# Rework of the FFN kernel's PSUM bank plan, the h hi/lo split, the weight-scale reduction and the order of the down-projection tail

A Trainium2 kernel in raw Bass, reviewed for correctness before it was run.

## The reference

~~~python
import numpy as np
import jax
import jax.numpy as jnp
def _softmax(x, axis=-1):
    return jax.nn.softmax(x, axis=axis)
def _gelu(x):
    return jax.nn.gelu(x, approximate=True)
def _silu(x):
    return jax.nn.silu(x)
def _sigmoid(x):
    return jax.nn.sigmoid(x)
def _layernorm(x, axis=-1, eps=1e-05):
    m = jnp.mean(x, axis=axis, keepdims=True)
    v = jnp.var(x, axis=axis, keepdims=True)
    return (x - m) / jnp.sqrt(v + eps)
def _scatter_add(tgt, idx, src, axis=0):
    return tgt.at[idx].add(src)
def _segment_sum(src, seg, n):
    return jax.ops.segment_sum(src, seg, n)
kernel_name = 'mk_adaln_ffn_d1_seqx_r8_3069ba'
def setup_inputs(seed: int=0):
    np.random.seed(seed)
    _w = jnp.asarray
    def _rec_inputs():
        import jax
        import jax.numpy as jnp
        _rk = jax.random.key(seed)
        x = -8.015e-05 + 0.9999 * jax.random.normal(jax.random.fold_in(_rk, 1), (32, 32, 256), jnp.float32)
        _lenS = 32 - jax.random.randint(jax.random.fold_in(_rk, 7), (32,), 0, max(1, 32 // 4) + 1, jnp.int32)
        _lenS2 = 32 - jax.random.randint(jax.random.fold_in(_rk, 8), (32,), 0, max(1, 32 // 4) + 1, jnp.int32)
        cond_1024 = 0.00191187 + 0.999416 * jax.random.normal(jax.random.fold_in(_rk, 11), (32, 128), jnp.float32)
        return (x, cond_1024)
    x, cond_1024 = _rec_inputs()
    def _L0_cond_setup():
        import jax, jax.numpy as jnp
        import numpy as np
        B, N, V_DIM, Q_DIM = (32, 100, 256, 128)
        key = jax.random.key(seed)
        k1, k2, k3, k4 = jax.random.split(key, 4)
        v = jax.random.normal(k1, (B, N, V_DIM), dtype=jnp.float32)
        q = jax.random.normal(k2, (B, Q_DIM), dtype=jnp.float32)
        W3 = jax.random.normal(k3, (Q_DIM, V_DIM), dtype=jnp.float32) * (1.0 / np.sqrt(Q_DIM))
        b3 = jnp.zeros((V_DIM,), dtype=jnp.float32)
        W2 = jax.random.normal(k4, (V_DIM, V_DIM), dtype=jnp.float32) * (1.0 / np.sqrt(V_DIM))
        b2 = jnp.zeros((V_DIM,), dtype=jnp.float32)
        return {'v': v, 'q': q, 'W3': W3, 'b3': b3, 'W2': W2, 'b2': b2}
    _L0_cond_all = _L0_cond_setup()
    _L0_cond_in = {k: v for k, v in _L0_cond_all.items() if k in ('W3', 'b3', 'W2', 'b2')}
    del _L0_cond_all
    def _L0_ffn_setup():
        import jax, jax.numpy as jnp
        import numpy as np
        D_MODEL = 256
        D_EXPERT = 1024
        EPS = 1e-08
        def ternary_quant(w):
            scale = jnp.mean(jnp.abs(w)) + EPS
            q = jnp.clip(jnp.round(w / scale), -1.0, 1.0) * scale
            return w + jax.lax.stop_gradient(q - w)
        key = jax.random.key(seed)
        k_x, k_up, k_gate, k_down = jax.random.split(key, 4)
        std_in = 1.0 / np.sqrt(D_MODEL)
        std_exp = 1.0 / np.sqrt(D_EXPERT)
        return {'x': jax.random.normal(k_x, (4, 256, D_MODEL), dtype=jnp.float32), 'W_up': jax.random.normal(k_up, (D_EXPERT, D_MODEL), dtype=jnp.float32) * std_in, 'W_gate': jax.random.normal(k_gate, (D_EXPERT, D_MODEL), dtype=jnp.float32) * std_in, 'W_down': jax.random.normal(k_down, (D_MODEL, D_EXPERT), dtype=jnp.float32) * std_exp}
    _L0_ffn_all = _L0_ffn_setup()
    _L0_ffn_in = {k: v for k, v in _L0_ffn_all.items() if k in ('W_up', 'W_gate', 'W_down')}
    del _L0_ffn_all
    return {'x': x, 'cond_1024': cond_1024, 'L0_cond_W3': _L0_cond_in['W3'], 'L0_cond_b3': _L0_cond_in['b3'], 'L0_cond_W2': _L0_cond_in['W2'], 'L0_cond_b2': _L0_cond_in['b2'], 'L0_ffn_W_up': _L0_ffn_in['W_up'], 'L0_ffn_W_gate': _L0_ffn_in['W_gate'], 'L0_ffn_W_down': _L0_ffn_in['W_down']}
def reference(x, cond_1024, L0_cond_W3, L0_cond_b3, L0_cond_W2, L0_cond_b2, L0_ffn_W_up, L0_ffn_W_gate, L0_ffn_W_down):
    import jax
    import jax.numpy as jnp
    def _L0_cond_ref(v, q, W3, b3, W2, b2):
        import jax, jax.numpy as jnp
        import numpy as np
        B, N, V_DIM, Q_DIM = (32, 100, 256, 128)
        q_emb = jax.nn.relu(q @ W3 + b3)
        n = v.shape[1]
        v_sum = jnp.sum(v, axis=1, keepdims=True)
        x = (n * v + v_sum) * q_emb[:, None, :]
        return jax.nn.relu(x @ W2 + b2)
    def _L0_ffn_ref(x, W_up, W_gate, W_down):
        import jax, jax.numpy as jnp
        import numpy as np
        D_MODEL = 256
        D_EXPERT = 1024
        EPS = 1e-08
        def ternary_quant(w):
            scale = jnp.mean(jnp.abs(w)) + EPS
            q = jnp.clip(jnp.round(w / scale), -1.0, 1.0) * scale
            return w + jax.lax.stop_gradient(q - w)
        wu = ternary_quant(W_up)
        wg = ternary_quant(W_gate)
        wd = ternary_quant(W_down)
        up = jnp.einsum('bsd,ed->bse', x, wu)
        gate = jnp.einsum('bsd,ed->bse', x, wg)
        hidden = jax.nn.silu(up) * gate
        return jnp.einsum('bse,de->bsd', hidden, wd)
    x = x + _L0_ffn_ref(_L0_cond_ref(x, cond_1024, L0_cond_W3, L0_cond_b3, L0_cond_W2, L0_cond_b2), L0_ffn_W_up, L0_ffn_W_gate, L0_ffn_W_down)
    return x
_drawn_inputs = setup_inputs
def setup_inputs(seed=0):
    import zlib
    import numpy as np
    out = dict(_drawn_inputs(seed))
    spreads = {'L0_cond_b3': (0.0, 0.1), 'L0_cond_b2': (0.0, 0.8)}
    factors = {}
    for name, (base, spread) in spreads.items():
        noise = np.random.default_rng([zlib.crc32(name.encode()), seed]).standard_normal(out[name].shape)
        drawn = base * np.exp(spread * noise) if base else spread * noise
        out[name] = jnp.asarray(drawn.astype(out[name].dtype))
    for name, factor in factors.items():
        out[name] = (out[name] * factor).astype(out[name].dtype)
    return out
~~~

## The kernel before

This version passed the check below.

~~~python
import concourse.bass as bass
from concourse import mybir
from contextlib import ExitStack
def adaln_ffn_kernel(nc: bass.Bass, x_t: bass.AP, small: bass.AP, w2: bass.AP,
                     w_up: bass.AP, w_gate: bass.AP, w_down: bass.AP, out: bass.AP):
    f32, f32r, bf16 = mybir.dt.float32, mybir.dt.float32r, mybir.dt.bfloat16
    ALU, ACT, AX = mybir.AluOpType, mybir.ActivationFunctionType, mybir.AxisListType
    P = 128
    NB, NTOK = small.shape[1] - 2 * P - 4, 32
    NQ, DT, QT = x_t.shape[1:]
    BQ = QT // NTOK
    ET = w_up.shape[1]
    HT = 2 * QT
    STEPS = 2 * ET
    LAG = 3
    RING = 8
    NW = ET * DT * P
    NCH = 4
    CT = ET // NCH
    COUNT = float(P * NW)
    EPS = 1e-8
    WB = 4
    UP, GATE, DOWN = range(3)
    HALVES = [[0, 1], [2, 3]]
    w_dram = [w_up, w_gate, w_down]
    ctx = ExitStack()
    with ctx:
        def sb(name, shape, dt):
            return ctx.enter_context(nc.sbuf_tensor(name, shape, dt))
        def sem(name):
            return ctx.enter_context(nc.semaphore(name))
        sm = sb("sm", list(small.shape), f32)
        w3_sb = sm[:, 0:2 * P]
        cond_sb = sm[:, 2 * P:2 * P + NB]
        b3_sb = sm[:, 2 * P + NB:2 * P + NB + 2]
        b2_sb = sm[:, 2 * P + NB + 2:2 * P + NB + 4]
        w2_sb = sb("w2_sb", [P, DT, DT * P], f32)
        x_sb = sb("x_sb", [P, NQ, DT, QT], f32)
        w_sb = [sb(f"w_sb{m}", [P, ET, DT, P], f32) for m in range(3)]
        neg = sb("neg", [P, 2, CT, DT, P], bf16)
        tern = [sb(f"tern{m}", [P, ET, DT, P], f32r) for m in range(3)]
        ones = sb("ones", [P, P], f32)
        warm = sb("warm", [P, HT], bf16)
        w_abs = sb("w_abs", [P, 2, ET, DT, P], f32)
        w_sgn = sb("w_sgn", [P, 2, ET, DT, P], bf16)
        silu_warm = sb("silu_warm", [P, 1], f32)
        abs_sum = sb("abs_sum", [P, 3, NCH], f32)
        thr = sb("thr", [P, 3, 2], f32)
        scale = sb("scale", [P, 3], f32)
        q_emb = sb("q_emb", [P, DT, NB], f32)
        v_sum = sb("v_sum", [P, DT, NB], f32)
        xc = sb("xc", [P, NQ, DT, QT], f32)
        h = sb("h", [P, DT, NQ, QT], f32)
        h_hi = sb("h_hi", [P, DT, NQ, QT], f32r)
        h_lo = sb("h_lo", [P, DT, NQ, QT], f32r)
        hid = sb("hid", [P, STEPS, HT], f32)
        hid_hi = sb("hid_hi", [P, RING, HT], f32r)
        hid_lo = sb("hid_lo", [P, RING, HT], f32r)
        y_sb = sb("y_sb", [P, NQ, DT, QT], f32)
        bank = [ctx.enter_context(nc.psum_tensor(f"bank{i}", [P, HT], f32)) for i in range(8)]
        Q_BANK, SUM_BANK, WARM_BANK = 6, 7, 5
        w2_bank = [[0, 1], [2, 3], [4, 5], [4, 5]]
        y_bank = [[4, 5], [6, 7]]
        s_small, s_w2, s_out = sem("s_small"), sem("s_w2"), sem("s_out")
        s_x = [sem(f"s_x{q}") for q in range(NQ)]
        s_w = [[sem(f"s_w{m}_{c}") for c in range(NCH)] for m in range(3)]
        s_const = sem("s_const")
        s_q = sem("s_q")
        s_qemb = sem("s_qemb")
        s_vsum = sem("s_vsum")
        s_xs = sem("s_xs")
        s_xc = sem("s_xc")
        s_hp = sem("s_hp")
        s_h = sem("s_h")
        s_hhi = sem("s_hhi")
        s_hlo = sem("s_hlo")
        s_abs = sem("s_abs")
        s_sum = sem("s_sum")
        s_thr = sem("s_thr")
        s_neg = sem("s_neg")
        s_tern = sem("s_tern")
        s_up = sem("s_up")
        s_silu = sem("s_silu")
        s_gate = sem("s_gate")
        s_hid = sem("s_hid")
        s_hihi = sem("s_hihi")
        s_hilo = sem("s_hilo")
        s_sgn = sem("s_sgn")
        s_down = sem("s_down")
        s_y = sem("s_y")
        s_fin = sem("s_fin")
        block = ctx.enter_context(nc.Block())
        def chunk(t, c):
            return t[:, c * CT:(c + 1) * CT, :, :]
        def half(t, hf):
            return t[:, 2 * hf:2 * hf + 2, :, :]
        @block.sync
        def _(sp):
            sp.dma_start(sm[:], small).then_inc(s_small, 16)
            sp.dma_start(x_sb[:, 0], x_t[:, 0]).then_inc(s_x[0], 16)
            sp.dma_start(w2_sb[:], w2).then_inc(s_w2, 16)
            sp.dma_start(x_sb[:, 1], x_t[:, 1]).then_inc(s_x[1], 16)
            for c in range(NCH):
                sp.dma_start(chunk(w_sb[UP], c), chunk(w_up, c)).then_inc(s_w[UP][c], 16)
            for q in range(2, NQ):
                sp.dma_start(x_sb[:, q], x_t[:, q]).then_inc(s_x[q], 16)
            for m in (GATE, DOWN):
                for c in range(NCH):
                    sp.dma_start(chunk(w_sb[m], c), chunk(w_dram[m], c)).then_inc(s_w[m][c], 16)
            n = 0
            for hf in range(2):
                for d in range(DT):
                    n += 1
                    sp.wait_ge(s_fin, n)
                    sp.dma_start(half(out, hf)[:, :, d], half(y_sb, hf)[:, :, d]).then_inc(s_out, 16)
            sp.wait_ge(s_out, 16 * n)
        @block.gpsimd
        def _(pool):
            nc.gpsimd.memset(warm[:], 0.0)
            nc.gpsimd.memset(ones[:], 1.0).then_inc(s_const, 1)
            for m in (GATE, DOWN):
                for c in range(NCH):
                    pool.wait_ge(s_w[m][c], 16)
                    nc.gpsimd.tensor_scalar(chunk(w_sgn[:, m - 1], c), chunk(w_sb[m], c), 0.0, -0.5,
                                            ALU.is_ge, ALU.add).then_inc(s_sgn, 1)
        @block.scalar
        def _(act):
            def abs_chunks(m, cs):
                for c in cs:
                    act.wait_ge(s_w[m][c], 16)
                    nc.scalar.activation(chunk(w_abs[:, m - 1] if m else tern[m], c), chunk(w_sb[m], c), ACT.Abs,
                                         accum_out=abs_sum[:, m, c:c + 1]).then_inc(s_abs, 1)
            def h_quarter(q):
                for d in range(DT):
                    act.wait_ge(s_hp, DT * q + d + 1)
                    ps = bank[w2_bank[q][d]][:, 0:QT]
                    nc.scalar.activation(h[:, d, q], ps, ACT.Relu, bias=b2_sb[:, d:d + 1]).then_inc(s_h, 1)
            def silu(i):
                act.wait_ge(s_up, i + 1)
                nc.scalar.activation(hid[:, i], bank[i % WB][:, :], ACT.Silu,
                                     scale=scale[:, UP:UP + 1]).then_inc(s_silu, 1)
            act.wait_ge(s_const, 1)
            nc.scalar.activation(silu_warm[:], warm[:, 0:1], ACT.Silu)
            abs_chunks(UP, range(NCH))
            act.wait_ge(s_small, 16)
            h_quarter(0)
            h_quarter(1)
            act.wait_ge(s_thr, 1)
            abs_chunks(GATE, [0, 1, 2])
            for i in range(4):
                silu(i)
            h_quarter(2)
            silu(4)
            abs_chunks(GATE, [3])
            silu(5)
            h_quarter(3)
            silu(6)
            silu(7)
            for i in range(ET, STEPS):
                silu(i)
                if i - ET < NCH:
                    abs_chunks(DOWN, [i - ET])
            for i in range(STEPS):
                act.wait_ge(s_hid, i + 1)
                if i >= RING:
                    act.wait_ge(s_down, i - RING + 1)
                nc.scalar.activation(hid_hi[:, i % RING], hid[:, i], ACT.Copy).then_inc(s_hihi, 1)
        @block.vector
        def _(dve):
            def x_quarter(q):
                bs = slice(BQ * q, BQ * (q + 1))
                dve.wait_ge(s_x[q], 16)
                xv = x_sb[:, q].rearrange("p d (b n) -> p d b n", n=NTOK)
                nc.vector.tensor_reduce(v_sum[:, :, bs], xv, AX.X, ALU.add).then_inc(s_vsum, 1)
                dve.wait_ge(s_vsum, q + 1)
                for d in range(DT):
                    last = nc.vector.scalar_tensor_tensor(
                        out=xc[:, q, d].rearrange("p (b n) -> p b n", n=NTOK), in0=xv[:, d], scalar=float(NTOK),
                        in1=v_sum[:, d, bs].unsqueeze(2).to_broadcast([P, BQ, NTOK]), op0=ALU.mult, op1=ALU.add)
                last.then_inc(s_xs, 1)
                if q == 0:
                    query_embedding()
                dve.wait_ge(s_xs, q + 1)
                nc.vector.tensor_tensor(
                    xc[:, q].rearrange("p d (b n) -> p d b n", n=NTOK),
                    xc[:, q].rearrange("p d (b n) -> p d b n", n=NTOK),
                    q_emb[:, :, bs].unsqueeze(3).to_broadcast([P, DT, BQ, NTOK]), ALU.mult).then_inc(s_xc, 1)
            def split_h(q):
                dve.wait_ge(s_h, DT * (q + 1))
                nc.vector.tensor_copy(h_hi[:, :, q], h[:, :, q]).then_inc(s_hhi, 1)
                dve.wait_ge(s_hhi, q + 1)
                nc.vector.tensor_tensor(h_lo[:, :, q], h[:, :, q], h_hi[:, :, q].bitcast(f32),
                                        ALU.subtract).then_inc(s_hlo, 1)
            def thresholds(m):
                dve.wait_ge(s_sum, m + 1)
                ps = bank[SUM_BANK][:, 0:1]
                nc.vector.tensor_scalar(thr[:, m, 0:1], ps, 0.5 / COUNT, 0.5 * EPS, ALU.mult, ALU.add)
                if m == UP:
                    nc.vector.tensor_scalar(thr[:, m, 1:2], ps, -0.5 / COUNT, -0.5 * EPS, ALU.mult, ALU.add)
                k = 1.0 if m == UP else 2.0
                nc.vector.tensor_scalar(scale[:, m:m + 1], ps, k / COUNT, k * EPS, ALU.mult,
                                        ALU.add).then_inc(s_thr, 1)
                dve.wait_ge(s_thr, m + 1)
            def negative_up(c):
                nc.vector.tensor_scalar(neg[:, c % 2], chunk(w_sb[UP], c), thr[:, UP, 1:2], None,
                                        ALU.is_lt).then_inc(s_neg, 1)
            def ternary(m, c):
                if m == UP:
                    dve.wait_ge(s_neg, c + 1)
                    nc.vector.scalar_tensor_tensor(
                        out=chunk(tern[m], c), in0=chunk(w_sb[m], c), scalar=thr[:, m, 0:1], in1=neg[:, c % 2],
                        op0=ALU.is_gt, op1=ALU.subtract).then_inc(s_tern, 1)
                else:
                    dve.wait_ge(s_sgn, NCH * (m - 1) + c + 1)
                    nc.vector.scalar_tensor_tensor(
                        out=chunk(tern[m], c), in0=chunk(w_abs[:, m - 1], c), scalar=thr[:, m, 0:1],
                        in1=chunk(w_sgn[:, m - 1], c), op0=ALU.is_gt, op1=ALU.mult).then_inc(s_tern, 1)
            def query_embedding():
                dve.wait_ge(s_q, 1)
                for d in range(DT):
                    last = nc.vector.tensor_scalar(q_emb[:, d], bank[Q_BANK][:, NB * d:NB * (d + 1)],
                                                   b3_sb[:, d:d + 1], 0.0, ALU.add, ALU.max)
                last.then_inc(s_qemb, 1)
                dve.wait_ge(s_qemb, 1)
            x_quarter(0)
            x_quarter(1)
            thresholds(UP)
            negative_up(0)
            negative_up(1)
            ternary(UP, 0)
            split_h(0)
            ternary(UP, 1)
            split_h(1)
            negative_up(2)
            x_quarter(2)
            ternary(UP, 2)
            negative_up(3)
            x_quarter(3)
            ternary(UP, 3)
            split_h(2)
            split_h(3)
            for m in (GATE, DOWN):
                thresholds(m)
                for c in range(NCH):
                    ternary(m, c)
            def finish(hf):
                for d in range(DT):
                    if d == 0:
                        dve.wait_ge(s_y, hf + 1)
                    else:
                        dve.wait_ge(s_down, ET * (hf + 1))
                    nc.vector.scalar_tensor_tensor(
                        out=half(y_sb, hf)[:, :, d],
                        in0=bank[y_bank[hf][d]][:, :].rearrange("p (q t) -> p q t", q=2),
                        scalar=scale[:, DOWN:DOWN + 1], in1=half(x_sb, hf)[:, :, d],
                        op0=ALU.mult, op1=ALU.add).then_inc(s_fin, 1)
            def hidden_low(i):
                dve.wait_ge(s_hihi, i + 1)
                nc.vector.tensor_tensor(hid_lo[:, i % RING], hid[:, i], hid_hi[:, i % RING].bitcast(f32),
                                        ALU.subtract).then_inc(s_hilo, 1)
            for i in range(STEPS):
                dve.wait_ge(s_gate, i + 1)
                dve.wait_ge(s_silu, i + 1)
                nc.vector.scalar_tensor_tensor(
                    out=hid[:, i], in0=bank[i % WB][:, :], scalar=scale[:, GATE:GATE + 1], in1=hid[:, i],
                    op0=ALU.mult, op1=ALU.mult).then_inc(s_hid, 1)
                if i:
                    hidden_low(i - 1)
                if i == ET + LAG:
                    finish(0)
            hidden_low(STEPS - 1)
            finish(1)
        @block.tensor
        def _(pe):
            def sum_matrix(m):
                pe.wait_ge(s_abs, NCH * (m + 1))
                if m:
                    pe.wait_ge(s_thr, m)
                for c in range(NCH):
                    last = nc.tensor.matmul(bank[SUM_BANK][:, 0:1], ones[:], abs_sum[:, m, c:c + 1],
                                            start=(c == 0), stop=(c == NCH - 1))
                last.then_inc(s_sum, 1)
            def w2_quarter(q):
                pe.wait_ge(s_xc, q + 1)
                if q == 3:
                    pe.wait_ge(s_h, DT * 3)
                for d in range(DT):
                    if q == 0 and d == 1:
                        sum_matrix(UP)
                    for k in range(DT):
                        last = nc.tensor.matmul(bank[w2_bank[q][d]][:, 0:QT], w2_sb[:, k, P * d:P * (d + 1)],
                                                xc[:, q, k], start=(k == 0), stop=(k == DT - 1))
                    last.then_inc(s_hp, 1)
            def h_tile(m, i, qs):
                n = 0
                for k in range(DT):
                    for part in (h_hi, h_lo):
                        last = nc.tensor.matmul(bank[i % WB][:, 0:HT] if len(qs) == 2 else
                                                bank[i % WB][:, QT * (qs[0] % 2):QT * (qs[0] % 2 + 1)],
                                                tern[m][:, i % ET, k], part[:, k, qs[0]:qs[-1] + 1],
                                                start=(n == 0), stop=(n == 2 * DT - 1))
                        n += 1
                return last
            def up(i):
                if i == ET:
                    pe.wait_ge(s_hlo, 4)
                if i < ET and i % CT == 0:
                    pe.wait_ge(s_tern, i // CT + 1)
                if i >= WB:
                    pe.wait_ge(s_silu, i - WB + 1)
                h_tile(UP, i, HALVES[i // ET]).then_inc(s_up, 1)
            def gate(i):
                if i < ET and i % CT == 0:
                    pe.wait_ge(s_tern, NCH + i // CT + 1)
                if i < WB:
                    pe.wait_ge(s_silu, STEPS - WB + i + 1)
                else:
                    pe.wait_ge(s_hid, i - WB + 1)
                h_tile(GATE, i, HALVES[i // ET]).then_inc(s_gate, 1)
            def down(i):
                hf, e = divmod(i, ET)
                if hf == 0 and e % CT == 0:
                    pe.wait_ge(s_tern, 2 * NCH + e // CT + 1)
                pe.wait_ge(s_hilo, i + 1)
                for d in range(DT):
                    for n, part in enumerate((hid_hi, hid_lo)):
                        last = nc.tensor.matmul(bank[y_bank[hf][d]][:, :], tern[DOWN][:, e, d], part[:, i % RING],
                                                start=(e == 0 and n == 0), stop=(e == ET - 1 and n == 1))
                    if e == ET - 1 and d == 0:
                        last.then_inc(s_y, 1)
                last.then_inc(s_down, 1)
            def warm_up():
                nc.tensor.matmul(bank[WARM_BANK][:, :], warm[:, 0:P], warm[:, :], start=True, stop=True)
            pe.wait_ge(s_const, 1)
            for _ in range(8):
                warm_up()
            pe.wait_ge(s_small, 16)
            for d in range(DT):
                last = nc.tensor.matmul(bank[Q_BANK][:, NB * d:NB * (d + 1)], w3_sb[:, P * d:P * (d + 1)],
                                        cond_sb, start=True, stop=True)
            last.then_inc(s_q, 1)
            for _ in range(5):
                warm_up()
            pe.wait_ge(s_w2, 16)
            w2_quarter(0)
            w2_quarter(1)
            for q in range(2):
                pe.wait_ge(s_hlo, q + 1)
                pe.wait_ge(s_tern, 1)
                for i in range(2):
                    last = h_tile(UP, i, [q])
                    if q:
                        last.then_inc(s_up, 1)
            up(2)
            up(3)
            w2_quarter(2)
            up(4)
            up(5)
            w2_quarter(3)
            up(6)
            up(7)
            for i in range(8, 13):
                up(i)
            sum_matrix(GATE)
            for i in range(13, STEPS):
                up(i)
            sum_matrix(DOWN)
            for i in range(STEPS + LAG):
                if i < STEPS:
                    gate(i)
                if i == LAG:
                    pe.wait_ge(s_thr, 3)
                if i >= LAG:
                    down(i - LAG)
def kernel(x, cond_1024, L0_cond_W3, L0_cond_b3, L0_cond_W2, L0_cond_b2, L0_ffn_W_up, L0_ffn_W_gate, L0_ffn_W_down):
    import numpy as np
    import concourse.bacc as bacc
    from concourse import mybir
    from concourse.bass_utils import run_bass_kernel_spmd
    P, NQ, DT = 128, 4, 2
    B, N, D = x.shape
    E = L0_ffn_W_up.shape[0]
    QT = B * N // NQ
    ET = E // P
    def lay(a):
        return np.ascontiguousarray(a)
    arrays = {
        "x_t": lay(np.asarray(x).reshape(NQ, QT, DT, P).transpose(3, 0, 2, 1)),
        "small": lay(np.concatenate([np.asarray(L0_cond_W3), np.asarray(cond_1024).T,
                                     np.asarray(L0_cond_b3).reshape(DT, P).T,
                                     np.asarray(L0_cond_b2).reshape(DT, P).T], axis=1)),
        "w2": lay(np.asarray(L0_cond_W2).reshape(DT, P, D).transpose(1, 0, 2)),
        "w_up": lay(np.asarray(L0_ffn_W_up).reshape(ET, P, DT, P).transpose(3, 0, 2, 1)),
        "w_gate": lay(np.asarray(L0_ffn_W_gate).reshape(ET, P, DT, P).transpose(3, 0, 2, 1)),
        "w_down": lay(np.asarray(L0_ffn_W_down).reshape(DT, P, ET, P).transpose(3, 2, 0, 1)),
    }
    nc = bacc.Bacc("TRN2", target_bir_lowering=False, num_devices=1)
    args = [nc.dram_tensor(name, a.shape, mybir.dt.from_np(a.dtype), kind="ExternalInput").ap()
            for name, a in arrays.items()]
    y = nc.dram_tensor("y_t", (P, NQ, DT, QT), mybir.dt.float32, kind="ExternalOutput").ap()
    adaln_ffn_kernel(nc, *args, y)
    got = run_bass_kernel_spmd(nc, [arrays], core_ids=[0]).results[0]["y_t"]
    return lay(got.transpose(1, 3, 2, 0)).reshape(B, N, D)
~~~

## The change

The change shortens the critical path at both ends of the kernel. ScalarE now produces the rounded `h_hi` of the first two quarters straight from PSUM, and VectorE takes one chunk of the `W_up` absolute sum. The cross-partition sums become a single four-column matmul followed by a small reduce. The gate phase rotates over three banks, so bank 3 is free to hold part of the last output, and the second half is finished and stored in three pieces, the first two overlapping the remaining matmuls.

~~~diff
--- before.py
+++ after.py
@@ -18,11 +18,12 @@
     NCH = 4
     CT = ET // NCH
     COUNT = float(P * NW)
     EPS = 1e-8
+    GB = 3
     WB = 4
     UP, GATE, DOWN = range(3)
-    HALVES = [[0, 1], [2, 3]]
+    HALVES = [slice(0, 2), slice(2, 4)]
     w_dram = [w_up, w_gate, w_down]
     ctx = ExitStack()
     with ctx:
         def sb(name, shape, dt):
@@ -44,8 +45,9 @@
         w_abs = sb("w_abs", [P, 2, ET, DT, P], f32)
         w_sgn = sb("w_sgn", [P, 2, ET, DT, P], bf16)
         silu_warm = sb("silu_warm", [P, 1], f32)
         abs_sum = sb("abs_sum", [P, 3, NCH], f32)
+        w_sum = sb("w_sum", [P, 3], f32)
         thr = sb("thr", [P, 3, 2], f32)
         scale = sb("scale", [P, 3], f32)
         q_emb = sb("q_emb", [P, DT, NB], f32)
         v_sum = sb("v_sum", [P, DT, NB], f32)
@@ -59,9 +61,9 @@
         y_sb = sb("y_sb", [P, NQ, DT, QT], f32)
         bank = [ctx.enter_context(nc.psum_tensor(f"bank{i}", [P, HT], f32)) for i in range(8)]
         Q_BANK, SUM_BANK, WARM_BANK = 6, 7, 5
         w2_bank = [[0, 1], [2, 3], [4, 5], [4, 5]]
-        y_bank = [[4, 5], [6, 7]]
+        pieces = [[(4, 0, 0, 2), (5, 1, 0, 2)], [(6, 0, 2, 4), (7, 1, 2, 3), (3, 1, 3, 4)]]
         s_small, s_w2, s_out = sem("s_small"), sem("s_w2"), sem("s_out")
         s_x = [sem(f"s_x{q}") for q in range(NQ)]
         s_w = [[sem(f"s_w{m}_{c}") for c in range(NCH)] for m in range(3)]
         s_const = sem("s_const")
@@ -71,11 +73,14 @@
         s_xs = sem("s_xs")
         s_xc = sem("s_xc")
         s_hp = sem("s_hp")
         s_h = sem("s_h")
+        s_hhi_first = sem("s_hhi_first")
         s_hhi = sem("s_hhi")
         s_hlo = sem("s_hlo")
         s_abs = sem("s_abs")
+        s_abs_last = sem("s_abs_last")
+        s_wsum = sem("s_wsum")
         s_sum = sem("s_sum")
         s_thr = sem("s_thr")
         s_neg = sem("s_neg")
         s_tern = sem("s_tern")
@@ -91,14 +96,12 @@
         s_fin = sem("s_fin")
         block = ctx.enter_context(nc.Block())
         def chunk(t, c):
             return t[:, c * CT:(c + 1) * CT, :, :]
-        def half(t, hf):
-            return t[:, 2 * hf:2 * hf + 2, :, :]
         @block.sync
         def _(sp):
+            sp.dma_start(x_sb[:, 0], x_t[:, 0]).then_inc(s_x[0], 16)
             sp.dma_start(sm[:], small).then_inc(s_small, 16)
-            sp.dma_start(x_sb[:, 0], x_t[:, 0]).then_inc(s_x[0], 16)
             sp.dma_start(w2_sb[:], w2).then_inc(s_w2, 16)
             sp.dma_start(x_sb[:, 1], x_t[:, 1]).then_inc(s_x[1], 16)
             for c in range(NCH):
                 sp.dma_start(chunk(w_sb[UP], c), chunk(w_up, c)).then_inc(s_w[UP][c], 16)
@@ -107,13 +110,12 @@
             for m in (GATE, DOWN):
                 for c in range(NCH):
                     sp.dma_start(chunk(w_sb[m], c), chunk(w_dram[m], c)).then_inc(s_w[m][c], 16)
             n = 0
-            for hf in range(2):
-                for d in range(DT):
-                    n += 1
-                    sp.wait_ge(s_fin, n)
-                    sp.dma_start(half(out, hf)[:, :, d], half(y_sb, hf)[:, :, d]).then_inc(s_out, 16)
+            for _, d, q0, q1 in pieces[0] + pieces[1]:
+                n += 1
+                sp.wait_ge(s_fin, n)
+                sp.dma_start(out[:, q0:q1, d], y_sb[:, q0:q1, d]).then_inc(s_out, 16)
             sp.wait_ge(s_out, 16 * n)
         @block.gpsimd
         def _(pool):
             nc.gpsimd.memset(warm[:], 0.0)
@@ -132,22 +134,28 @@
                                          accum_out=abs_sum[:, m, c:c + 1]).then_inc(s_abs, 1)
             def h_quarter(q):
                 for d in range(DT):
                     act.wait_ge(s_hp, DT * q + d + 1)
-                    ps = bank[w2_bank[q][d]][:, 0:QT]
-                    nc.scalar.activation(h[:, d, q], ps, ACT.Relu, bias=b2_sb[:, d:d + 1]).then_inc(s_h, 1)
+                    nc.scalar.activation(h[:, d, q], bank[w2_bank[q][d]][:, 0:QT], ACT.Relu,
+                                         bias=b2_sb[:, d:d + 1]).then_inc(s_h, 1)
+            def h_high_quarter(q):
+                for d in range(DT):
+                    nc.scalar.activation(h_hi[:, d, q], bank[w2_bank[q][d]][:, 0:QT], ACT.Relu,
+                                         bias=b2_sb[:, d:d + 1]).then_inc(s_hhi_first, 1)
             def silu(i):
                 act.wait_ge(s_up, i + 1)
                 nc.scalar.activation(hid[:, i], bank[i % WB][:, :], ACT.Silu,
                                      scale=scale[:, UP:UP + 1]).then_inc(s_silu, 1)
             act.wait_ge(s_const, 1)
             nc.scalar.activation(silu_warm[:], warm[:, 0:1], ACT.Silu)
-            abs_chunks(UP, range(NCH))
+            abs_chunks(UP, range(NCH - 1))
             act.wait_ge(s_small, 16)
             h_quarter(0)
+            h_high_quarter(0)
             h_quarter(1)
-            act.wait_ge(s_thr, 1)
+            h_high_quarter(1)
             abs_chunks(GATE, [0, 1, 2])
+            act.wait_ge(s_thr, UP + 1)
             for i in range(4):
                 silu(i)
             h_quarter(2)
             silu(4)
@@ -162,9 +170,12 @@
                     abs_chunks(DOWN, [i - ET])
             for i in range(STEPS):
                 act.wait_ge(s_hid, i + 1)
                 if i >= RING:
-                    act.wait_ge(s_down, i - RING + 1)
+                    if i - RING == ET - 1:
+                        act.wait_ge(s_y, len(pieces[0]))
+                    else:
+                        act.wait_ge(s_down, i - RING + 1)
                 nc.scalar.activation(hid_hi[:, i % RING], hid[:, i], ACT.Copy).then_inc(s_hihi, 1)
         @block.vector
         def _(dve):
             def x_quarter(q):
@@ -185,16 +196,22 @@
                     xc[:, q].rearrange("p d (b n) -> p d b n", n=NTOK),
                     xc[:, q].rearrange("p d (b n) -> p d b n", n=NTOK),
                     q_emb[:, :, bs].unsqueeze(3).to_broadcast([P, DT, BQ, NTOK]), ALU.mult).then_inc(s_xc, 1)
             def split_h(q):
-                dve.wait_ge(s_h, DT * (q + 1))
-                nc.vector.tensor_copy(h_hi[:, :, q], h[:, :, q]).then_inc(s_hhi, 1)
-                dve.wait_ge(s_hhi, q + 1)
+                if q < 2:
+                    dve.wait_ge(s_hhi_first, DT * (q + 1))
+                else:
+                    dve.wait_ge(s_h, DT * (q + 1))
+                    nc.vector.tensor_copy(h_hi[:, :, q], h[:, :, q]).then_inc(s_hhi, 1)
+                    dve.wait_ge(s_hhi, q - 1)
                 nc.vector.tensor_tensor(h_lo[:, :, q], h[:, :, q], h_hi[:, :, q].bitcast(f32),
                                         ALU.subtract).then_inc(s_hlo, 1)
             def thresholds(m):
                 dve.wait_ge(s_sum, m + 1)
-                ps = bank[SUM_BANK][:, 0:1]
+                nc.vector.tensor_reduce(w_sum[:, m:m + 1], bank[SUM_BANK][:, 0:NCH], AX.X,
+                                        ALU.add).then_inc(s_wsum, 1)
+                dve.wait_ge(s_wsum, m + 1)
+                ps = w_sum[:, m:m + 1]
                 nc.vector.tensor_scalar(thr[:, m, 0:1], ps, 0.5 / COUNT, 0.5 * EPS, ALU.mult, ALU.add)
                 if m == UP:
                     nc.vector.tensor_scalar(thr[:, m, 1:2], ps, -0.5 / COUNT, -0.5 * EPS, ALU.mult, ALU.add)
                 k = 1.0 if m == UP else 2.0
@@ -221,10 +238,31 @@
                     last = nc.vector.tensor_scalar(q_emb[:, d], bank[Q_BANK][:, NB * d:NB * (d + 1)],
                                                    b3_sb[:, d:d + 1], 0.0, ALU.add, ALU.max)
                 last.then_inc(s_qemb, 1)
                 dve.wait_ge(s_qemb, 1)
+            def finish(hf):
+                for n, (b, d, q0, q1) in enumerate(pieces[hf]):
+                    dve.wait_ge(s_y, len(pieces[0]) * hf + n + 1)
+                    nc.vector.scalar_tensor_tensor(
+                        out=y_sb[:, q0:q1, d],
+                        in0=bank[b][:, 0:QT * (q1 - q0)].rearrange("p (q t) -> p q t", t=QT),
+                        scalar=scale[:, DOWN:DOWN + 1], in1=x_sb[:, q0:q1, d],
+                        op0=ALU.mult, op1=ALU.add).then_inc(s_fin, 1)
+            def hidden_low(i):
+                dve.wait_ge(s_hihi, i + 1)
+                nc.vector.tensor_tensor(hid_lo[:, i % RING], hid[:, i], hid_hi[:, i % RING].bitcast(f32),
+                                        ALU.subtract).then_inc(s_hilo, 1)
+            def hidden(i):
+                dve.wait_ge(s_gate, i + 1)
+                dve.wait_ge(s_silu, i + 1)
+                nc.vector.scalar_tensor_tensor(
+                    out=hid[:, i], in0=bank[i % GB][:, :], scalar=scale[:, GATE:GATE + 1], in1=hid[:, i],
+                    op0=ALU.mult, op1=ALU.mult).then_inc(s_hid, 1)
             x_quarter(0)
             x_quarter(1)
+            dve.wait_ge(s_w[UP][NCH - 1], 16)
+            nc.vector.tensor_reduce(abs_sum[:, UP, NCH - 1:NCH], chunk(w_sb[UP], NCH - 1), AX.XYZ, ALU.add,
+                                    apply_absolute_value=True).then_inc(s_abs_last, 1)
             thresholds(UP)
             negative_up(0)
             negative_up(1)
             ternary(UP, 0)
@@ -238,67 +276,49 @@
             x_quarter(3)
             ternary(UP, 3)
             split_h(2)
             split_h(3)
-            for m in (GATE, DOWN):
-                thresholds(m)
-                for c in range(NCH):
-                    ternary(m, c)
-            def finish(hf):
-                for d in range(DT):
-                    if d == 0:
-                        dve.wait_ge(s_y, hf + 1)
-                    else:
-                        dve.wait_ge(s_down, ET * (hf + 1))
-                    nc.vector.scalar_tensor_tensor(
-                        out=half(y_sb, hf)[:, :, d],
-                        in0=bank[y_bank[hf][d]][:, :].rearrange("p (q t) -> p q t", q=2),
-                        scalar=scale[:, DOWN:DOWN + 1], in1=half(x_sb, hf)[:, :, d],
-                        op0=ALU.mult, op1=ALU.add).then_inc(s_fin, 1)
-            def hidden_low(i):
-                dve.wait_ge(s_hihi, i + 1)
-                nc.vector.tensor_tensor(hid_lo[:, i % RING], hid[:, i], hid_hi[:, i % RING].bitcast(f32),
-                                        ALU.subtract).then_inc(s_hilo, 1)
+            thresholds(GATE)
+            for c in range(NCH):
+                ternary(GATE, c)
+            thresholds(DOWN)
+            ternary(DOWN, 0)
             for i in range(STEPS):
-                dve.wait_ge(s_gate, i + 1)
-                dve.wait_ge(s_silu, i + 1)
-                nc.vector.scalar_tensor_tensor(
-                    out=hid[:, i], in0=bank[i % WB][:, :], scalar=scale[:, GATE:GATE + 1], in1=hid[:, i],
-                    op0=ALU.mult, op1=ALU.mult).then_inc(s_hid, 1)
+                hidden(i)
                 if i:
                     hidden_low(i - 1)
+                if i < NCH - 1:
+                    ternary(DOWN, i + 1)
                 if i == ET + LAG:
                     finish(0)
             hidden_low(STEPS - 1)
             finish(1)
         @block.tensor
         def _(pe):
             def sum_matrix(m):
-                pe.wait_ge(s_abs, NCH * (m + 1))
+                pe.wait_ge(s_abs, NCH * (m + 1) - 1)
+                if m == UP:
+                    pe.wait_ge(s_abs_last, 1)
                 if m:
                     pe.wait_ge(s_thr, m)
-                for c in range(NCH):
-                    last = nc.tensor.matmul(bank[SUM_BANK][:, 0:1], ones[:], abs_sum[:, m, c:c + 1],
-                                            start=(c == 0), stop=(c == NCH - 1))
-                last.then_inc(s_sum, 1)
+                nc.tensor.matmul(bank[SUM_BANK][:, 0:NCH], ones[:], abs_sum[:, m], start=True,
+                                 stop=True).then_inc(s_sum, 1)
             def w2_quarter(q):
                 pe.wait_ge(s_xc, q + 1)
                 if q == 3:
                     pe.wait_ge(s_h, DT * 3)
                 for d in range(DT):
-                    if q == 0 and d == 1:
+                    if q == 1 and d == 1:
                         sum_matrix(UP)
                     for k in range(DT):
                         last = nc.tensor.matmul(bank[w2_bank[q][d]][:, 0:QT], w2_sb[:, k, P * d:P * (d + 1)],
                                                 xc[:, q, k], start=(k == 0), stop=(k == DT - 1))
                     last.then_inc(s_hp, 1)
-            def h_tile(m, i, qs):
+            def h_tile(m, i, out, qs):
                 n = 0
                 for k in range(DT):
                     for part in (h_hi, h_lo):
-                        last = nc.tensor.matmul(bank[i % WB][:, 0:HT] if len(qs) == 2 else
-                                                bank[i % WB][:, QT * (qs[0] % 2):QT * (qs[0] % 2 + 1)],
-                                                tern[m][:, i % ET, k], part[:, k, qs[0]:qs[-1] + 1],
+                        last = nc.tensor.matmul(out, tern[m][:, i % ET, k], part[:, k, qs],
                                                 start=(n == 0), stop=(n == 2 * DT - 1))
                         n += 1
                 return last
             def up(i):
@@ -307,49 +327,55 @@
                 if i < ET and i % CT == 0:
                     pe.wait_ge(s_tern, i // CT + 1)
                 if i >= WB:
                     pe.wait_ge(s_silu, i - WB + 1)
-                h_tile(UP, i, HALVES[i // ET]).then_inc(s_up, 1)
+                h_tile(UP, i, bank[i % WB][:, :], HALVES[i // ET]).then_inc(s_up, 1)
             def gate(i):
                 if i < ET and i % CT == 0:
                     pe.wait_ge(s_tern, NCH + i // CT + 1)
-                if i < WB:
+                if i < GB:
                     pe.wait_ge(s_silu, STEPS - WB + i + 1)
                 else:
-                    pe.wait_ge(s_hid, i - WB + 1)
-                h_tile(GATE, i, HALVES[i // ET]).then_inc(s_gate, 1)
-            def down(i):
+                    pe.wait_ge(s_hid, i - GB + 1)
+                h_tile(GATE, i, bank[i % GB][:, :], HALVES[i // ET]).then_inc(s_gate, 1)
+            def down(i, n):
                 hf, e = divmod(i, ET)
-                if hf == 0 and e % CT == 0:
-                    pe.wait_ge(s_tern, 2 * NCH + e // CT + 1)
-                pe.wait_ge(s_hilo, i + 1)
-                for d in range(DT):
-                    for n, part in enumerate((hid_hi, hid_lo)):
-                        last = nc.tensor.matmul(bank[y_bank[hf][d]][:, :], tern[DOWN][:, e, d], part[:, i % RING],
-                                                start=(e == 0 and n == 0), stop=(e == ET - 1 and n == 1))
-                    if e == ET - 1 and d == 0:
-                        last.then_inc(s_y, 1)
-                last.then_inc(s_down, 1)
+                b, d, q0, q1 = pieces[hf][n]
+                if n == 0:
+                    pe.wait_ge(s_hilo, i + 1)
+                    if hf == 0 and e % CT == 0:
+                        pe.wait_ge(s_tern, 2 * NCH + e // CT + 1)
+                if b < WB and e == 0:
+                    pe.wait_ge(s_silu, STEPS)
+                ts = slice(QT * (q0 % 2), QT * (q0 % 2 + q1 - q0))
+                for k, part in enumerate((hid_hi, hid_lo)):
+                    last = nc.tensor.matmul(bank[b][:, 0:QT * (q1 - q0)], tern[DOWN][:, e, d],
+                                            part[:, i % RING, ts], start=(e == 0 and k == 0),
+                                            stop=(e == ET - 1 and k == 1))
+                if e == ET - 1:
+                    last.then_inc(s_y, 1)
+                elif n == len(pieces[hf]) - 1:
+                    last.then_inc(s_down, 1)
             def warm_up():
                 nc.tensor.matmul(bank[WARM_BANK][:, :], warm[:, 0:P], warm[:, :], start=True, stop=True)
             pe.wait_ge(s_const, 1)
-            for _ in range(8):
+            for _ in range(6):
                 warm_up()
             pe.wait_ge(s_small, 16)
             for d in range(DT):
                 last = nc.tensor.matmul(bank[Q_BANK][:, NB * d:NB * (d + 1)], w3_sb[:, P * d:P * (d + 1)],
                                         cond_sb, start=True, stop=True)
             last.then_inc(s_q, 1)
-            for _ in range(5):
+            for _ in range(4):
                 warm_up()
             pe.wait_ge(s_w2, 16)
             w2_quarter(0)
             w2_quarter(1)
             for q in range(2):
                 pe.wait_ge(s_hlo, q + 1)
                 pe.wait_ge(s_tern, 1)
                 for i in range(2):
-                    last = h_tile(UP, i, [q])
+                    last = h_tile(UP, i, bank[i % WB][:, QT * q:QT * (q + 1)], q)
                     if q:
                         last.then_inc(s_up, 1)
             up(2)
             up(3)
@@ -358,21 +384,22 @@
             up(5)
             w2_quarter(3)
             up(6)
             up(7)
-            for i in range(8, 13):
+            for i in range(8, STEPS):
                 up(i)
-            sum_matrix(GATE)
-            for i in range(13, STEPS):
-                up(i)
-            sum_matrix(DOWN)
-            for i in range(STEPS + LAG):
-                if i < STEPS:
-                    gate(i)
-                if i == LAG:
-                    pe.wait_ge(s_thr, 3)
+                if i == 8:
+                    sum_matrix(GATE)
+                if i == 14:
+                    sum_matrix(DOWN)
+            for i in range(STEPS):
+                gate(i)
                 if i >= LAG:
-                    down(i - LAG)
+                    for n in range(len(pieces[(i - LAG) // ET])):
+                        down(i - LAG, n)
+            for n in range(len(pieces[1])):
+                for i in range(STEPS - LAG, STEPS):
+                    down(i, n)
 def kernel(x, cond_1024, L0_cond_W3, L0_cond_b3, L0_cond_W2, L0_cond_b2, L0_ffn_W_up, L0_ffn_W_gate, L0_ffn_W_down):
     import numpy as np
     import concourse.bacc as bacc
     from concourse import mybir
~~~

## The check

The check is the build for the chip, then a run in the instruction-level simulator with its race detector on. The run must end, and the outputs must be finite and agree with the reference within bounds. The ways it can end:

A. it passes
B. a data race: two accesses to the same memory (SBUF, PSUM or DRAM) that nothing orders, a PSUM bank conflict among them
C. a semaphore race: a wait that different increments can meet, or an increment or clear that is not ordered with a wait and can change what the wait sees
D. deadlock or hang: instructions wait on each other for ever, whether the build finds the cycle, the simulator stops, or the run times out
E. NaN or inf turns up in an output or on the way
F. wrong values: finite, but they differ from the reference by more than the check allows
G. a read of memory that was never written or still holds another tile's data, or an access out of bounds
H. the build refuses the kernel: no space, an operand or instruction that the hardware rules do not allow, or a check of the builder such as low-precision accumulation
I. the chip stops the program with an error

## The review, before the run

Sizes: `ET`=8, `STEPS`=16, `QT`=256, `HT`=512, `RING`=8, `LAG`=3, `GB`=3, `WB`=4, `NCH`=4.

**Gate banks.** `gate(i)` writes `bank[i % GB]` and `hidden(i)` reads the same index.
- For i=0,1,2, `s_silu` must reach 13, 14, 15. Those are `silu(12)`, `silu(13)` and `silu(14)`, the last readers of banks 0, 1 and 2.
- From i=3 the wait is `s_hid >= i-2`, the reader of the same bank three steps earlier.

**Bank 3 as an output bank.** Its last earlier use is `up(15)`/`silu(15)`. `if b < WB and e == 0: pe.wait_ge(s_silu, STEPS)` covers that, and gates never touch bank 3.

**Bank 7.** The explicit `pe.wait_ge(s_thr, 3)` is gone. The first down matmul into bank 7 is `down(8, 1)`, after `s_hilo >= 9`. VectorE reaches that only after `thresholds(DOWN)`, so the read of the sums is ordered before it.

**`s_y` and `s_down` counts.**
- Half 0 gives `s_down` 1..7 for i=0..6 and `s_y` 1, 2 at i=7.
- Half 1 gives `s_down` 8..14 and `s_y` 3, 4, 5.
- ScalarE at i=8..14 waits `s_down` 1..7. At i=15 it waits `s_y >= 2`, the true end of step 7, so ring slot 7 is safe.
- `hid_lo` is ordered behind this through `s_hihi`.
- `finish` waits 1, 2, then 3, 4, 5, matching PE order. SP makes five stores on `s_fin` 1..5 and waits for 80.

**Tail loop.** The main loop runs all pieces for steps 0..12. The tail runs steps 13..15 for each piece. Piece 0 waits for `s_hilo` up to 16, so later pieces need no wait. The three open accumulation groups lie in banks 6, 7 and 3, so no start flag clears another group's bits. Slices `ts` are 0:512, 0:256 and 256:512, as required.

**Progress.** `down(i-3)` follows `gate(i)` and needs `hidden_low(i-3)`, which VectorE runs after `hidden(i-2)`; that gate is already issued. `finish(0)` at i=11 needs `down(7)`, which PE runs at i=10. `ternary(DOWN, 1..3)` runs at VectorE steps 0..2, ahead of `s_tern` 10..12.

**Scale sums.**
- `s_abs` totals 3+4+4, matching waits of 3, 7 and 11.
- `abs_sum[:, UP, 3]` comes from VectorE under `s_abs_last`, after its own `s_w[UP][3]` wait.
- Moving `sum_matrix(UP)` into quarter 1 is no cycle: VectorE finishes `x_quarter(1)` and the reduce before waiting on `s_sum`.
- `w_sum` is guarded by `s_wsum`. Bank 7 is rewritten only after `s_thr >= m`.
- Chunk 3 of `tern[UP]` loses its scratch write, but `ternary(UP, 3)` writes it fully before use.

**`h_hi` from ScalarE.** `split_h(0/1)` waits `s_hhi_first` 2 and 4. It also reads `h`, written by earlier ScalarE instructions. ScalarE is strict FIFO, and the old code already leaned on in-order completion across engines with the `warm` memset and `s_const`. PE rewrites banks 0..3 only after `s_hlo`, which follows both ScalarE reads of those banks. For q=2,3, `s_hhi >= q-1` means 1 and 2, which is right.

**Numerics.** `h_hi` is the same Relu of the same PSUM value, written as f32r, just as `hid_hi` already was through ScalarE. The sum order changes thresholds by about 1e-7 relative, so a flipped ternary weight is unlikely and would be small.

**Shapes and space.** `part[:, k, q]` is [P, 256]. The one-quarter `finish` views are [P, 1, 256] on all sides. The SBUF tensors grow by 12 bytes per partition. No name is left pointing at `half` or `y_bank`.

**Least trusted place.** The reduce `AX.XYZ, ALU.add, apply_absolute_value=True` is a new builder form, [P,2,2,128] into [P,1]. If the builder or simulator treats it differently, the build fails or the scale is wrong. Second is the `h` read ordered only through `s_hhi_first`.

Chances: A 87%, B 4%, C 1%, D 2%, E 0.5%, F 2%, G 0.5%, H 2.5%, I 0.5%.

Forecast: A.

## The result

The version failed with a data race.

~~~text
RaceCondition: Single-core race (core 0)
WRITE(neg) without proper synchronization with prior op READ(neg) which is DVE instruction #18, but this WRITE is only synchronized with DVE instructions through #17.
Prior Instruction I-253 : DVE TensorScalarPtr wait:S[s_neg]>=1 out=[dt.float32r@tern0_set:[[2048, 128], [1, 512]]] in=[dt.float32@w_sb0_set:[[2048, 128], [1, 512]], dt.float32@thr_set:[[6, 128], [1, 1]], dt.bfloat16@neg_set:[[1024, 128], [1, 512]]] op0=AluOpType.is_gt reverse0=False op1=AluOpType.subtract reverse1=False apply_transpose=False is_tensor_scalar_addr=False is_scalar_tensor_tensor=True is_tensor_tensor_scan=False negate_second_output=False  update:S[s_tern]++1
Current Instruction I-260 : DVE TensorScalarPtr out=[dt.bfloat16@neg_set:[[1024, 128], [1, 512]]] in=[dt.float32@w_sb0_set+1024:[[2048, 128], [1, 512]], dt.float32@thr_set+1:[[6, 128], [1, 1]]] op0=AluOpType.is_lt reverse0=False op1=AluOpType.bypass reverse1=False apply_transpose=False is_tensor_scalar_addr=False is_scalar_tensor_tensor=False is_tensor_tensor_scan=False negate_second_output=False  update:S[s_neg]++1
~~~

## The repair

A later version passed the same check. Against the failing version:

~~~diff
--- before.py
+++ after.py
@@ -38,7 +38,7 @@
         w2_sb = sb("w2_sb", [P, DT, DT * P], f32)
         x_sb = sb("x_sb", [P, NQ, DT, QT], f32)
         w_sb = [sb(f"w_sb{m}", [P, ET, DT, P], f32) for m in range(3)]
-        neg = sb("neg", [P, 2, CT, DT, P], bf16)
+        neg = sb("neg", [P, NCH, CT, DT, P], bf16)
         tern = [sb(f"tern{m}", [P, ET, DT, P], f32r) for m in range(3)]
         ones = sb("ones", [P, P], f32)
         warm = sb("warm", [P, HT], bf16)
@@ -219,13 +219,13 @@
                                         ALU.add).then_inc(s_thr, 1)
                 dve.wait_ge(s_thr, m + 1)
             def negative_up(c):
-                nc.vector.tensor_scalar(neg[:, c % 2], chunk(w_sb[UP], c), thr[:, UP, 1:2], None,
+                nc.vector.tensor_scalar(neg[:, c], chunk(w_sb[UP], c), thr[:, UP, 1:2], None,
                                         ALU.is_lt).then_inc(s_neg, 1)
             def ternary(m, c):
                 if m == UP:
                     dve.wait_ge(s_neg, c + 1)
                     nc.vector.scalar_tensor_tensor(
-                        out=chunk(tern[m], c), in0=chunk(w_sb[m], c), scalar=thr[:, m, 0:1], in1=neg[:, c % 2],
+                        out=chunk(tern[m], c), in0=chunk(w_sb[m], c), scalar=thr[:, m, 0:1], in1=neg[:, c],
                         op0=ALU.is_gt, op1=ALU.subtract).then_inc(s_tern, 1)
                 else:
                     dve.wait_ge(s_sgn, NCH * (m - 1) + c + 1)
~~~

## Which parts matter

Each of these was run through the same check:

- only the part of the repair at lines 41 to 41 (from `neg = sb("neg", [P, 2, CT, DT, P], bf16)`) of the failing version: failed with a data race, as before
- only the part of the repair at lines 222 to 222 (from `nc.vector.tensor_scalar(neg[:, c % 2], chunk(w_sb[UP], c), thr[:, UP, `) of the failing version: was refused by the build ("IndexError: index 2 for dimension 1 is out of range [0, 2) for [128, 2, 2, 2, 128]. Note bass does not support negative indexing. /   line 428, in kernel: adaln_ffn_kernel(nc, *args, y) /   line 179, in adaln_ffn_kernel: @block.vector")
- only the part of the repair at lines 228 to 228 (from `out=chunk(tern[m], c), in0=chunk(w_sb[m], c), scalar=thr[:, m, 0:1], i`) of the failing version: was refused by the build ("IndexError: index 2 for dimension 1 is out of range [0, 2) for [128, 2, 2, 2, 128]. Note bass does not support negative indexing. /   line 428, in kernel: adaln_ffn_kernel(nc, *args, y) /   line 179, in adaln_ffn_kernel: @block.vector")
- the repair without its part at lines 41 to 41 (from `neg = sb("neg", [P, 2, CT, DT, P], bf16)`) of the failing version: was refused by the build ("IndexError: index 2 for dimension 1 is out of range [0, 2) for [128, 2, 2, 2, 128]. Note bass does not support negative indexing. /   line 428, in kernel: adaln_ffn_kernel(nc, *args, y) /   line 179, in adaln_ffn_kernel: @block.vector")
- the repair without its part at lines 222 to 222 (from `nc.vector.tensor_scalar(neg[:, c % 2], chunk(w_sb[UP], c), thr[:, UP, `) of the failing version: failed with a data race, as before
- the repair without its part at lines 228 to 228 (from `out=chunk(tern[m], c), in0=chunk(w_sb[m], c), scalar=thr[:, m, 0:1], i`) of the failing version: gave wrong values ("output 0 (32, 32, 256): relative error 4.991e-01 (under 2e-2 is asked for); farthest at (16, 8, 109): 258.2651062011719 for 0.5525394082069397")

## Why

**The fault.** `neg` has two slots, `neg = sb("neg", [P, 2, CT, DT, P], bf16)`, and both `negative_up(c)` and `ternary(UP, c)` index it with `neg[:, c % 2]`. Chunk 2 therefore reuses chunk 0's slot, and `negative_up(2)` may write only after `ternary(UP, 0)` has read. `negative_up` contains no wait, and VectorE never waits on `s_tern`. The reuse was protected only by waits that other code happened to make in between.

**The two instructions.** I-253 waits for `s_neg` >= 1 and writes the start of `tern0`, so it is `ternary(UP, 0)`. I-260 reads `w_sb0_set+1024`. A chunk is `CT*DT*P` = 2·2·128 = 512 elements, so offset 1024 is chunk 2 and I-260 is `negative_up(2)`. Both address `neg` at offset 0.

**The count.** VectorE's instructions after the change, counted from 1, are:
- `x_quarter(0)` with the query embedding: #1 to #6.
- `x_quarter(1)`: #7 to #10.
- The new reduce of the last `W_up` chunk: #11.
- `thresholds(UP)`: #12 to #15.
- `negative_up(0)` and `negative_up(1)`: #16 and #17.
- `ternary(UP, 0)`: #18.
- `split_h(0)`, `ternary(UP, 1)`, `split_h(1)`: #19, #20, #21.
- `negative_up(2)`: #22.

The last VectorE increment that VectorE itself waits on before #22 is `s_neg` >= 2 in `ternary(UP, 1)`, and #17 raises it. That gives the tool's figures: the read is #18, and the write is synchronised only through #17.

**What the change removed.** Before, `split_h(0)` and `split_h(1)` each issued a VectorE `tensor_copy` into `h_hi` and then ran `dve.wait_ge(s_hhi, q + 1)`. The first copy came after `ternary(UP, 0)`, so that wait also put the chunk 0 read behind it. The new branch for `q < 2` waits on `s_hhi_first`, which ScalarE raises. ScalarE's chain goes back through `s_hp` to matmuls fed by `x_quarter(0)` and `x_quarter(1)` and, through `sum_matrix(UP)` on the same queue, to the reduce at #11; these VectorE instructions are all earlier than #18, so it says nothing about `ternary(UP, 0)`.

`negative_up(3)` reuses slot 1 but follows `x_quarter(2)`. That routine waits for `s_vsum` >= 3 on a VectorE reduce issued after `ternary(UP, 1)`. By this reading only chunk 2 was exposed.

**The repair.** It gives each of the four chunks its own slot and indexes write and read with `c`. No slot is written twice, so there is no reuse left to order. This cures the hazard and does not merely hide it.

All three lines are needed:
- Enlarging the buffer alone raced as before, because `c % 2` still used two slots.
- Either index line alone, or both without the larger buffer, was refused with an IndexError on index 2.
- Leaving the write at `c % 2` raced as before. The write into slot 0 is what collides.
- Leaving only the read at `c % 2` ran on to wrong values. Chunk 2's mask was written to slot 2 while chunk 2 read slot 0.

The repair touches nothing else. The bank plan, the `AX.XYZ` reduce, the output pieces and the `s_hhi_first` ordering of `h` all stand in the version that passed.

A one-line alternative would be `dve.wait_ge(s_tern, 1)` before `negative_up(2)`; not run.

## On a chip

Probably only the checker objects, but nothing shown settles it. The Trainium skill's PSUM page calls VectorE's queue strict FIFO, and its VectorE page measured a same-engine read-after-write going stale with no semaphore, with one intervening VectorE instruction removing it. Here three VectorE instructions lie between the read and the overwrite, and this write-after-read was not run on a chip.

## The review in hindsight

The review gave B 4% and forecast A. The step that went wrong is "`h_hi` from ScalarE": "`split_h(0/1)` waits `s_hhi_first` 2 and 4. It also reads `h`, written by earlier ScalarE instructions." It checked that the new wait covers `h_hi` and `h`. It assumed without checking that the deleted `dve.wait_ge(s_hhi, q + 1)` had ordered nothing else.

`neg` appears nowhere in the review, although it is a two-slot buffer used by four chunks. The reuse could be read off `neg[:, c % 2]`, the call order `ternary(UP, 0)` to `negative_up(2)`, and a `negative_up` without any wait. Listing VectorE's waits on its own increments between those two calls would have found only `s_neg` >= 2, which ends at `negative_up(1)`.

The review did ask the right question of another removed wait: "The explicit `pe.wait_ge(s_thr, 3)` is gone." It did not ask it of the VectorE one. Its least trusted place, the `AX.XYZ` reduce, stands unchanged in the version that passed.

## What to carry to other kernels

When a step moves to another engine, the old engine may lose a wait on its own increments. List every buffer reuse on that engine which the wait covered by accident, including buffers the change never mentions. For each slot indexed with a modulus, find the wait that puts the last read before the next write, on the same engine too, since the race detector did not accept VectorE's program order alone here. If slots are added as the cure, change the size, the write index and the read index together: every partial combination run here failed.
